# Multi-head attention with normalised queries, residual and a clipped sign-weight dense branch

A Trainium2 kernel in raw Bass, and a series of changes to it. Each change is traced through the code, then its result is given.

The kernel walks the batch in half steps of `DUOS` = 32 duos, eight heads at a time, with the sizes working out to `NA` = 2, `J` = 4, `UNITS` = 64 and `TILES` = 128. TensorE computes scores, weighted values, the score tiles for row maxima and, in `ahead` half steps, ten jobs of `AHEAD` that prepare the next batch. ScalarE takes exponentials and copies PSUM out, VectorE reduces maxima and statistics, GpSimd normalises, splits queries and adds the residual, and the Sync engine moves data. Scores and jobs share two `score_ps` tiles, and maxima share three `ring` banks. Every hand-over is ordered by a counting semaphore, and `tile` and `bank` make TensorE wait for the consumer of the previous user of the same buffer.

## The inputs

The reference program's inputs, by name, type and shape:

~~~text
L0_attn_queries: float32 [16, 1024, 256]
L0_attn_keys: float32 [1, 1024, 256]
L0_attn_values: float32 [1, 1024, 256]
L0_attn_Wq_w: float32 [256, 256]
L0_attn_Wq_b: float32 [256]
L0_attn_Wk_w: float32 [256, 256]
L0_attn_Wk_b: float32 [256]
L0_attn_Wv_w: float32 [256, 256]
L0_attn_Wv_b: float32 [256]
L0_ffn_weights: float32 [256, 256]
L0_ffn_scale: float32 [256]
L0_ffn_bias: float32 [256]
~~~

## The kernel

This version passes the check below.

~~~python
from contextlib import ExitStack
import concourse.bass as bass
from concourse import mybir
FP32 = mybir.dt.float32
BF16 = mybir.dt.bfloat16
FP32R = mybir.dt.float32r
ALU = mybir.AluOpType
ACT = mybir.ActivationFunctionType
AX = mybir.AxisListType
def attention_block(nc: bass.Bass, x, keys_t, values_t, wq_t, bq, wk_t, bk, wv_t, bv, wf_t, scale, bias, out):
    P = 128
    NB, S, H = x.shape
    T = keys_t.shape[1]
    NH = 16
    DH = H // NH
    EPS = 1e-5
    LIMIT = 100.0
    BANK = 512
    IC = H // P
    HALF = NH // 2
    GROUP = 4
    J = H * 4 // S * 4
    NST = S // P
    NTH = T // BANK
    NTC = T // P
    NA = S // BANK
    TERMS = (0, 0, 1)
    KTERMS = (0, 1, 0)
    KS = len(TERMS) * DH
    MROWS = 3
    KM = KS + MROWS
    SIDES = 2
    SIDE = P // SIDES
    PAIRS = HALF // SIDES
    LOADS = SIDES * 2 * len(TERMS) * 16
    QUADS = HALF // GROUP * NA * (NTC // 2)
    UNITS = QUADS * GROUP
    DUOS = UNITS // 2
    TILES = HALF * NST * NTH
    EXP_SCALE = float(DH) ** -0.5
    ctx = ExitStack()
    with ctx:
        def sb(name, shape, dt):
            return ctx.enter_context(nc.sbuf_tensor(name, shape, dt))
        def sem(name):
            return ctx.enter_context(nc.semaphore(name))
        recip_dram = nc.dram_tensor("recip", (HALF, S), FP32, kind="Internal").ap()
        kstack = sb("kstack", [P, NH // SIDES, T], FP32R)
        qstack = [sb(f"qstack{i}", [P, PAIRS, S], FP32R) for i in range(2)]
        kstack_f = kstack[:, :, :].bitcast(FP32)
        qstack_f = [q[:, :, :].bitcast(FP32) for q in qstack]
        vones = sb("vones", [P, NTC, NH, DH, 2], FP32)
        probs = sb("probs", [P, 2 * GROUP, 2 * BANK], FP32)
        parts = sb("parts", [P, 2, 2, S], FP32)
        parts_r = parts[:, :, :, :].bitcast(FP32R)
        proj = sb("proj", [P, 2, BANK], FP32)
        mrows = sb("mrows", [MROWS * HALF, S], FP32)
        xin = sb("xin", [P, NA, J, H], FP32)
        xn = sb("xn", [P, NA, J, H], FP32)
        xnT = sb("xnT", [P, NA, IC, BANK], FP32)
        dense = sb("dense", [P, NA, 2, BANK], FP32)
        base_new = sb("base_new", [P, NA, J * H], FP32)
        base_cur = sb("base_cur", [P, NA, J * H], FP32)
        taken = sb("taken", [P, 2, BANK], FP32)
        fin = sb("fin", [P, 2, S], FP32)
        wq_sb = sb("wq_sb", [P, IC, H], FP32)
        wf_sb = sb("wf_sb", [P, IC, H], FP32)
        bias_parts = sb("bias_parts", [3, H], BF16)
        bias_ones = sb("bias_ones", [3, P], BF16)
        sums = sb("sums", [HALF * S // P, P], FP32)
        ident = sb("ident", [P, P], FP32)
        identb = sb("identb", [P, P], BF16)
        mx = sb("mx", [P, NST, HALF, NTH], FP32)
        mneg = sb("mneg", [P, NST, HALF], FP32)
        mrest = sb("mrest", [P, NST, HALF], FP32)
        mparts = sb("mparts", [P, NST, SIDES, MROWS, PAIRS], BF16)
        stats = sb("stats", [P, NA, J, 6], FP32)
        meanvar = sb("meanvar", [P, NA, J, 2], FP32)
        rstd = sb("rstd", [P, NA, J], FP32)
        shift = sb("shift", [P, NA, J], FP32)
        newton = sb("newton", [P, J], FP32)
        varp = sb("varp", [P, J], FP32)
        const = sb("const", [P, 5], FP32)
        bq_sb = sb("bq_sb", [P, 2], FP32)
        bk_sb = sb("bk_sb", [P, 2], FP32)
        C_EPS, C_MHALF, C_3HALF, C_MONE, C_ONE = (const[:, i:i + 1] for i in range(5))
        ones_row = vones[0:1, 0, 0:HALF, :, 1]
        keys_sb = probs[:, 0:2, :]
        vals_sb = probs[:, 2:4, :]
        wk_sb = probs[:, 4, 0:BANK].rearrange("p (c o) -> p c o", c=IC)
        wv_sb = probs[:, 4, BANK:2 * BANK].rearrange("p (c o) -> p c o", c=IC)
        wft_sb = probs[:, 5, 0:BANK].rearrange("p (c o) -> p c o", c=IC)
        sign_sb = probs[:, 5, BANK:2 * BANK].rearrange("p (c o) -> p c o", c=IC)
        key_proj = [dense[:, a, :, :] for a in range(NTH)]
        key_parts = [base_cur[:, :, :], fin[:, :, :]]
        key_parts_r = [part.bitcast(FP32R) for part in key_parts]
        scale_row = probs[0:1, 6, 0:H]
        bv_row = probs[0:1, 6, H:2 * H]
        bias_row = probs[0:1, 6, 2 * H:3 * H]
        bias_hml = probs[0:1, 7, 0:2 * H].bitcast(BF16).rearrange("o (k c) -> o k c", c=H)
        score_ps = [ctx.enter_context(nc.psum_tensor(f"score_ps{i}", [P, 2 * BANK], FP32)) for i in range(2)]
        value_ps = ctx.enter_context(nc.psum_tensor("value_ps", [P, BANK], FP32))
        RING = 3
        ring = [ctx.enter_context(nc.psum_tensor(f"ring{i}", [P, BANK], FP32)) for i in range(RING)]
        s_id = sem("s_id")
        s_ones = sem("s_ones")
        s_wk = sem("s_wk")
        s_wv = sem("s_wv")
        s_wf = sem("s_wf")
        s_wq = sem("s_wq")
        s_kp = sem("s_kp")
        s_kr = sem("s_kr")
        s_kc = sem("s_kc")
        s_ks = sem("s_ks")
        s_kd = sem("s_kd")
        s_vp = sem("s_vp")
        s_vr = sem("s_vr")
        s_sc = sem("s_sc")
        s_bs = sem("s_bs")
        s_bd = sem("s_bd")
        s_sg = sem("s_sg")
        s_ws = sem("s_ws")
        s_xin = sem("s_xin")
        s_stats = sem("s_stats")
        s_mv = sem("s_mv")
        s_rc = sem("s_rc")
        s_rstd = sem("s_rstd")
        s_xn = sem("s_xn")
        s_xT = sem("s_xT")
        s_xTc = sem("s_xTc")
        s_q = sem("s_q")
        s_qr = sem("s_qr")
        s_qc = sem("s_qc")
        s_split = sem("s_split")
        s_load = [[sem(f"s_load{i}{g}") for g in range(2)] for i in range(2)]
        s_f = sem("s_f")
        s_dense = sem("s_dense")
        s_clip = sem("s_clip")
        s_nrm = sem("s_nrm")
        s_base = sem("s_base")
        s_badd = sem("s_badd")
        s_bcopy = sem("s_bcopy")
        s_mm = sem("s_mm")
        s_mx = sem("s_mx")
        s_mc = sem("s_mc")
        s_ms = sem("s_ms")
        s_mT = sem("s_mT")
        s_mrow = sem("s_mrow")
        s_rows = [sem(f"s_rows{i}") for i in range(2)]
        s_scores = sem("s_scores")
        s_probs = sem("s_probs")
        s_pv = sem("s_pv")
        s_taken = sem("s_taken")
        s_pack = sem("s_pack")
        s_keep = sem("s_keep")
        s_spread = sem("s_spread")
        s_gather = [sem(f"s_gather{i}") for i in range(2)]
        s_rec = sem("s_rec")
        s_norm = sem("s_norm")
        s_res = sem("s_res")
        s_out = sem("s_out")
        def wait(eng, s, value):
            if not (isinstance(value, int) and value <= 0):
                eng.wait_ge(s, value)
        def quad_of(q):
            return q // (NA * NTC // 2), q // (NTC // 2) % NA, q % (NTC // 2)
        def unit_of(u):
            g, a, tp = quad_of(u // GROUP)
            return 2 * g + u % 2, a, 2 * tp + u % GROUP // 2
        def ring_order(jobs, first):
            return [(*job, (first + n) % RING) for n, job in enumerate(jobs)]
        AHEAD = ([("turn", a, 0) for a in range(NA)] + [("project", a, i) for a in range(NA) for i in range(2)]
                 + [("dense", a, i) for a in range(NA) for i in range(2)])
        AHEAD_DUOS = [1, 3, 5, 7, 10, 12, 15, 18, 21, 24]
        LEAD = 48
        ROWS_DUO = 22
        RECIP_UNIT = 14
        KEY_JOBS = ring_order([(n // 2, n % 2) for n in range(2 * NTH)], 0)
        SCALE_BANK = len(KEY_JOBS) % RING
        VALUE_JOBS = ring_order([(n,) for n in range(NTC // 2)], len(KEY_JOBS) + 1)
        assert (len(KEY_JOBS) + 1 + len(VALUE_JOBS)) % RING == 0 and LEAD % RING == 0
        assert (TILES + 1) % RING == 0 and (len(AHEAD) + UNITS) % 2 == 0 and TILES == 4 * DUOS
        assert (TILES - LEAD) // 4 < ROWS_DUO
        def duo_maxima(d):
            return [(LEAD + 4 * d + k, (4 * d + k + (d > ROWS_DUO)) % RING) for k in range(4)]
        ROWS_BANK = 4 * (ROWS_DUO + 1) % RING
        def duo_job(d):
            return (AHEAD[AHEAD_DUOS.index(d)], AHEAD_DUOS.index(d)) if d in AHEAD_DUOS else (None, None)
        def score_tile(u, ahead):
            return (u + (sum(2 * d + 1 <= u for d in AHEAD_DUOS) if ahead else 0)) % 2
        def place(b, hh, n):
            if n >= TILES:
                if hh == 1 and isinstance(b, int) and b == NB - 1:
                    return None
                b, hh, n = (b, 1, n - TILES) if hh == 0 else (b + 1, 0, n - TILES)
            pair, st, th, side = n // (SIDES * NST * NTH), n // (SIDES * NTH) % NST, n // SIDES % NTH, n % SIDES
            return b, hh, side, pair, st, th
        def run(eng, half_step):
            half_step(0, 0, True, None, None, True, False)
            half_step(0, 1, True, (0, 0), None, False, True)
            with eng.Fori(1, NB - 1) as b:
                half_step(b, 0, True, (b - 1, 1), (b - 1, 0), True, False)
                half_step(b, 1, True, (b, 0), (b - 1, 1), False, True)
            half_step(NB - 1, 0, True, (NB - 2, 1), (NB - 2, 0), False, False)
            half_step(NB - 1, 1, True, (NB - 1, 0), (NB - 2, 1), False, False)
            half_step(NB, 0, False, (NB - 1, 1), (NB - 1, 0), False, False)
            half_step(NB, 1, False, None, (NB - 1, 1), False, False)
        block = ctx.enter_context(nc.Block())
        @block.sync
        def _(sp):
            def load_x(b):
                sp.dma_start(xin[:, :, :, :], x[b].rearrange("(a p j) c -> p a j c", p=P, j=J)).then_inc(s_xin, 16)
            def stack_keys(oc):
                for side in range(SIDES):
                    for r, term in enumerate(KTERMS):
                        row = side * SIDE + r * DH
                        sp.dma_start(kstack_f[row:row + DH, oc * PAIRS:(oc + 1) * PAIRS, :],
                                     key_parts[term][side * SIDE:(side + 1) * SIDE, oc, :]).then_inc(s_kd, 16)
            def fixed(value):
                return value if isinstance(value, int) else sp.to_reg(value)
            def pack_sums(b, hh):
                first, second = fixed((b * 4 + hh * 2 + 2) * 32), fixed((b * 4 + hh * 2 + 2) * 32)
                sp.wait_ge(s_gather[0], first)
                sp.wait_ge(s_gather[1], second)
                sp.dma_start(sums[:, :], fin[0:P:DH, 1, :]).then_inc(s_pack, 16)
            def spread_reciprocals(b, hh):
                sp.wait_ge(s_rec, b * 2 + hh + 1)
                sp.dma_start(recip_dram.rearrange("h (c s) -> (h c) s", s=P), sums[:, :]).then_inc(s_keep, 16)
                sp.wait_ge(s_keep, (b * 2 + hh + 1) * 16)
                sp.dma_start(fin[:, 1, :], recip_dram.unsqueeze(1).broadcast_to([HALF, DH, S])).then_inc(s_spread, 16)
            def load_queries(b, hh, g):
                for side in range(SIDES):
                    for pair in (2 * g, 2 * g + 1):
                        for r, term in enumerate(TERMS):
                            row = side * SIDE + r * DH
                            sp.dma_start(qstack_f[hh][row:row + DH, pair, :],
                                         parts[side * SIDE + pair:(side + 1) * SIDE:PAIRS, term, hh, :]
                                         ).then_inc(s_load[hh][g], 16)
            def gather(b, hh, a):
                before, now = fixed((b * 2 + hh) * 16), fixed(b * 8 + hh * 4 + a + 1)
                if a == 0:
                    wait(sp, s_out, before)
                sp.wait_ge(s_taken, now)
                g = a // NA
                for side in range(SIDES):
                    row = side * SIDE + g * 2 * DH
                    sp.dma_start(fin[row:row + 2 * DH, :, (a % NA) * BANK:(a % NA + 1) * BANK],
                                 taken[side * SIDE:(side + 1) * SIDE, a % 2, :]).then_inc(s_gather[a % 2], 16)
            load_x(0)
            sp.dma_start(wk_sb, wk_t.rearrange("(c p) o -> p c o", p=P)).then_inc(s_wk, 16)
            sp.dma_start(bk_sb[:, :], bk).then_inc(s_wk, 16)
            sp.dma_start(keys_sb, keys_t.rearrange("(c p) t -> p c t", p=P)).then_inc(s_wk, 16)
            sp.dma_start(wft_sb, wf_t.rearrange("(c p) o -> p c o", p=P)).then_inc(s_wf, 16)
            sp.dma_start(scale_row, scale).then_inc(s_wf, 16)
            sp.dma_start(bias_row, bias).then_inc(s_wf, 16)
            sp.dma_start(wq_sb[:, :, :], wq_t.rearrange("(c p) o -> p c o", p=P)).then_inc(s_wq, 16)
            sp.dma_start(bq_sb[:, :], bq).then_inc(s_wq, 16)
            sp.dma_start(vals_sb, values_t.rearrange("(c p) t -> p c t", p=P)).then_inc(s_wv, 16)
            sp.dma_start(wv_sb, wv_t.rearrange("(c p) o -> p c o", p=P)).then_inc(s_wv, 16)
            sp.dma_start(bv_row, bv).then_inc(s_wv, 16)
            sp.wait_ge(s_bs, 4)
            sp.dma_start(bias_parts[:, :], bias_hml[:, 0:3, :]).then_inc(s_bd, 16)
            sp.wait_ge(s_ks, NA)
            sp.wait_ge(s_ones, 3)
            for oc in range(2):
                stack_keys(oc)
            sp.wait_ge(s_split, NA)
            load_queries(0, 0, 0)
            sp.wait_ge(s_kd, 2 * SIDES * len(KTERMS) * 16)
            def scored(b, hh, units):
                now = fixed((b * 2 + hh) * UNITS + units)
                sp.wait_ge(s_scores, now)
            def half_step(b, hh, now, att, last, prep, ahead):
                if now:
                    if last:
                        scored(*last, UNITS)
                    load_queries(b, hh, 1)
                if last:
                    gather(*last, 3)
                    pack_sums(*last)
                if prep:
                    sp.wait_ge(s_badd, b * 4 + 4)
                    load_x(b + 1)
                if last:
                    spread_reciprocals(*last)
                    fb, fh = last
                    result = out[fb].rearrange("(f p j) c -> f p (j c)", f=2, p=P)[fh]
                    sp.wait_ge(s_res, fb * 2 + fh + 1)
                    sp.dma_start(result, fin[:, 1, :]).then_inc(s_out, 16)
                if now and hh == 1:
                    sp.wait_ge(s_badd, b * 4 + 4)
                    sp.dma_start(base_cur[:, :, :], base_new[:, :, :]).then_inc(s_bcopy, 16)
                if att:
                    gather(*att, 0)
                if now and hh == 0:
                    if att:
                        scored(*att, UNITS // 2)
                    load_queries(b, 1, 0)
                if ahead:
                    sp.wait_ge(s_split, b * NA + 2 * NA)
                    scored(*att, UNITS // 2)
                    load_queries(b + 1, 0, 0)
                if att:
                    gather(*att, 1)
                if now:
                    sp.wait_ge(s_mrow, b * 2 + hh + 1)
                    for side in range(SIDES):
                        sp.dma_start(qstack_f[hh][side * SIDE + KS:side * SIDE + KM, :, :],
                                     mrows[side * MROWS * PAIRS:(side + 1) * MROWS * PAIRS, :]
                                     ).then_inc(s_rows[hh], 16)
                if att:
                    gather(*att, 2)
            run(sp, half_step)
            sp.wait_ge(s_out, NB * 2 * 16)
        @block.tensor
        def _(pe):
            users, tile_users = [], []
            def bank(b, n, s, per, k, shift=0):
                if len(users) >= RING:
                    s0, per0, k0, shift0 = users[-RING]
                    wait(pe, s0, (b + shift0) * per0 + k0)
                assert n == len(users) % RING
                users.append((s, per, k, shift))
                return ring[n]
            def tile(b, n, s, per, k, shift=0):
                if len(tile_users) >= 2:
                    s0, per0, k0, shift0 = tile_users[-2]
                    wait(pe, s0, (b + shift0) * per0 + k0)
                assert n == len(tile_users) % 2
                tile_users.append((s, per, k, shift))
                return score_ps[n]
            def scores(b, hh, att, u, to):
                pair, a, tc = unit_of(u)
                ab, ah = att
                if u == 0:
                    pe.wait_ge(s_rows[ah], ab * 32 + 32)
                ps = tile(b, to, s_probs, 2 * UNITS, (hh - 1) * UNITS + u + 1)
                for side in range(SIDES):
                    rows = slice(side * SIDE, side * SIDE + KM)
                    mm = pe.matmul(ps[:, side * BANK:(side + 1) * BANK],
                                   kstack[rows, ah * PAIRS + pair, tc * P:(tc + 1) * P],
                                   qstack[ah][rows, pair, a * BANK:(a + 1) * BANK], start=True, stop=True)
                mm.then_inc(s_scores, 1)
            def weigh(b, hh, q, c):
                g, a, tp = quad_of(q)
                if c == 0:
                    pe.wait_ge(s_probs, b * 2 * UNITS + hh * UNITS + GROUP * (q + 1))
                    if tp == 0:
                        wait(pe, s_taken, b * 8 + hh * 4 + q // 4)
                for h4 in range(GROUP):
                    side, j = h4 // 2, h4 % 2
                    mm = pe.matmul(value_ps[h4 * 32:(h4 + 1) * 32, :],
                                   vones[:, 2 * tp + c, hh * HALF + side * PAIRS + 2 * g + j, :, :],
                                   probs[:, q % 2 * GROUP + c * 2 + j, side * BANK:(side + 1) * BANK],
                                   start=(tp == 0 and c == 0), stop=(tp == NTC // 2 - 1 and c == 1))
                if c == 1:
                    mm.then_inc(s_pv, 1)
            def maxima(b, hh, n, to):
                where = place(b, hh, n)
                if where is None:
                    assert to == len(users) % RING
                    users.append(users[-RING])
                    return
                nb, nh, side, pair, st, th = where
                if n % (TILES // 2) == 0:
                    pe.wait_ge(s_load[nh][pair // 2], nb * LOADS + LOADS)
                rows = slice(side * SIDE, side * SIDE + KS)
                ps = bank(b, to, s_mx, 2 * TILES, hh * TILES + n + 1)
                pe.matmul(ps[:, :], qstack[nh][rows, pair, st * P:(st + 1) * P],
                          kstack[rows, nh * PAIRS + pair, th * BANK:(th + 1) * BANK],
                          start=True, stop=True).then_inc(s_mm, 1)
            def turn_maxima(b, hh, to):
                ps = bank(b, to, s_mrow, 2, hh + 1)
                pe.wait_ge(s_ms, b * 2 + hh + 1)
                rows = ps[0:MROWS * HALF, :].bitcast(BF16)
                for st in range(NST):
                    mm = pe.transpose(rows[:, st * P:(st + 1) * P], mparts[:, st, :, :, :], identb[:, :])
                mm.then_inc(s_mT, 1)
            def next_batch(b, kind, a, i, to):
                if kind == "turn":
                    ps = tile(b, to, s_xTc, 2, a + 1, 1)
                    pe.wait_ge(s_xn, (b + 1) * NA + a + 1)
                    for ic in range(IC):
                        for j in range(J):
                            mm = pe.transpose(ps[:, ic * BANK + j * P:ic * BANK + (j + 1) * P],
                                              xn[:, a, j, ic * P:(ic + 1) * P], ident[:, :])
                    mm.then_inc(s_xT, 1)
                elif kind == "project":
                    ps = tile(b, to, s_qr, 4, a * 2 + i + 1, 1)
                    pe.wait_ge(s_xTc, (b + 1) * NA + a + 1)
                    for ic in range(IC):
                        mm = pe.matmul(ps[:, 0:BANK], wq_sb[:, ic, i * P:(i + 1) * P], xnT[:, a, ic, :],
                                       start=(ic == 0), stop=(ic == IC - 1))
                    mm.then_inc(s_q, 1)
                else:
                    ps = tile(b, to, s_dense, 4, a * 2 + i + 1, 1)
                    for j in range(2):
                        dst = ps[:, j * H:(j + 1) * H]
                        pe.matmul(dst, bias_ones[:, :], bias_parts[:, :], start=True, stop=False)
                        for ic in range(IC):
                            col = (i * 2 + j) * P
                            mm = pe.matmul(dst, xnT[:, a, ic, col:col + P], wf_sb[:, ic, :],
                                           start=False, stop=(ic == IC - 1))
                    mm.then_inc(s_f, 1)
            pe.wait_ge(s_wk, 48)
            for n, (a, oc, to) in enumerate(KEY_JOBS):
                ps = bank(-1, to, s_kr, 0, n + 1)
                for ic in range(IC):
                    mm = pe.matmul(ps[:, :], wk_sb[:, ic, oc * P:(oc + 1) * P],
                                   keys_sb[:, ic, a * BANK:(a + 1) * BANK],
                                   start=(ic == 0), stop=(ic == IC - 1))
                mm.then_inc(s_kp, 1)
            pe.wait_ge(s_id, 6)
            pe.wait_ge(s_wf, 48)
            ps = bank(-1, SCALE_BANK, s_ws, 0, 1)
            pe.matmul(ps[:, 0:H], ones_row, scale_row, start=True, stop=True).then_inc(s_sc, 1)
            pe.wait_ge(s_wq, 32)
            for n, job in enumerate(AHEAD):
                if job == ("dense", 0, 0):
                    pe.wait_ge(s_bd, 16)
                    pe.wait_ge(s_ones, 3)
                    pe.wait_ge(s_ws, 1)
                next_batch(-1, *job, n % 2)
            pe.wait_ge(s_wv, 48)
            for n, to in VALUE_JOBS:
                ps = bank(-1, to, s_vr, 0, n + 1)
                for i in range(2):
                    tc = 2 * n + i
                    dst = ps[:, i * H:(i + 1) * H]
                    pe.matmul(dst, ones_row, bv_row, start=True, stop=False)
                    for ic in range(IC):
                        mm = pe.matmul(dst, vals_sb[:, ic, tc * P:(tc + 1) * P], wv_sb[:, ic, :],
                                       start=False, stop=(ic == IC - 1))
                mm.then_inc(s_vp, 1)
            pe.wait_ge(s_kd, 2 * SIDES * len(KTERMS) * 16)
            for n in range(LEAD):
                maxima(-1, 1, TILES + n, n % RING)
            def half_step(b, hh, now, att, last, prep, ahead):
                if hh == 0:
                    users[-RING:] = [(s, per, k, shift - 1) for s, per, k, shift in users[-RING:]]
                    tile_users[-2:] = [(s, per, k, shift - 1) for s, per, k, shift in tile_users[-2:]]
                for d in range(DUOS):
                    most = duo_maxima(d)
                    job, n = duo_job(d)
                    if att:
                        scores(b, hh, att, 2 * d, score_tile(2 * d, ahead))
                    if ahead and job:
                        next_batch(b, *job, (2 * d + 1 + n) % 2)
                    if att:
                        scores(b, hh, att, 2 * d + 1, score_tile(2 * d + 1, ahead))
                    if now:
                        for n, to in most[:2]:
                            maxima(b, hh, n, to)
                    if last if d < 2 else att:
                        weigh(*(last if d < 2 else att), (d // 2 - 1) % QUADS, d % 2)
                    if now:
                        for n, to in most[2:]:
                            maxima(b, hh, n, to)
                        if d == ROWS_DUO:
                            turn_maxima(b, hh, ROWS_BANK)
            run(pe, half_step)
        @block.scalar
        def _(act):
            def exponentials(b, hh, u, src):
                q = u // GROUP
                if u % GROUP == 0:
                    wait(act, s_pv, b * 2 * QUADS + hh * QUADS + q - 1)
                act.wait_ge(s_scores, b * 2 * UNITS + hh * UNITS + u + 1)
                nc.scalar.activation(probs[:, q % 2 * GROUP + u % GROUP, :], score_ps[src][:, :],
                                     ACT.Exp, scale=EXP_SCALE).then_inc(s_probs, 1)
            def take(b, hh, a):
                wait(act, s_gather[a % 2], (b * 4 + hh * 2 + a // 2) * 32)
                act.wait_ge(s_pv, b * 2 * QUADS + hh * QUADS + 4 * a + 4)
                nc.scalar.activation(taken[:, a % 2, :], value_ps[:, :], ACT.Copy).then_inc(s_taken, 1)
            def take_rows(b, hh):
                act.wait_ge(s_mT, b * 2 + hh + 1)
                wait(act, s_rows[1 - hh], (b + hh) * 32)
                nc.scalar.activation(mrows[:, :], ring[ROWS_BANK][0:MROWS * HALF, :].bitcast(BF16),
                                     ACT.Copy).then_inc(s_mrow, 1)
            def take_job(b, kind, a, i, src):
                if kind == "turn":
                    wait(act, s_f, (b + 1) * 4)
                    act.wait_ge(s_xT, (b + 1) * NA + a + 1)
                    nc.scalar.activation(xnT[:, a, :, :], score_ps[src][:, :].rearrange("p (c s) -> p c s", c=IC),
                                         ACT.Copy).then_inc(s_xTc, 1)
                elif kind == "project":
                    if i == 0:
                        wait(act, s_split, (b + 1) * NA + a)
                    act.wait_ge(s_q, (b + 1) * 4 + a * 2 + i + 1)
                    nc.scalar.activation(proj[:, i, :], score_ps[src][:, 0:BANK], ACT.Relu,
                                         bias=bq_sb[:, i:i + 1]).then_inc(s_qr, 1)
                else:
                    if a == 0 and i == 0:
                        wait(act, s_badd, (b + 1) * 4)
                    act.wait_ge(s_f, (b + 1) * 4 + a * 2 + i + 1)
                    nc.scalar.activation(dense[:, a, i, :], score_ps[src][:, 0:BANK], ACT.Copy).then_inc(s_dense, 1)
            act.wait_ge(s_wk, 48)
            for n, (a, oc, src) in enumerate(KEY_JOBS):
                act.wait_ge(s_kp, n + 1)
                nc.scalar.activation(key_proj[a][:, oc, :], ring[src][:, :], ACT.Relu,
                                     bias=bk_sb[:, oc:oc + 1]).then_inc(s_kr, 1)
            act.wait_ge(s_wq, 32)
            for n, job in enumerate(AHEAD):
                if job == ("dense", 0, 0):
                    act.wait_ge(s_ks, NTH)
                take_job(-1, *job, n % 2)
            act.wait_ge(s_id, 6)
            for n, src in VALUE_JOBS:
                act.wait_ge(s_vp, n + 1)
                nc.scalar.activation(vones[:, 2 * n:2 * n + 2, :, :, 0],
                                     ring[src][:, :].rearrange("p (i h d) -> p i h d", i=2, d=DH),
                                     ACT.Relu).then_inc(s_vr, 1)
            def half_step(b, hh, now, att, last, prep, ahead):
                for d in range(DUOS):
                    job, n = duo_job(d)
                    if att:
                        exponentials(*att, 2 * d, score_tile(2 * d, ahead))
                    if ahead and job:
                        take_job(b, *job, (2 * d + 1 + n) % 2)
                    if att:
                        exponentials(*att, 2 * d + 1, score_tile(2 * d + 1, ahead))
                    if last and d == 1:
                        take(*last, 3)
                    if att and d % 8 == 1 and d > 1:
                        take(*att, d // 8 - 1)
                    if now and d == ROWS_DUO:
                        take_rows(b, hh)
            run(act, half_step)
        @block.vector
        def _(dve):
            def reduce_bank(b, hh, n, src):
                where = place(b, hh, n)
                if where is None:
                    return
                side, pair, st, th = where[2:]
                h = side * PAIRS + pair
                dve.wait_ge(s_mm, b * 2 * TILES + hh * TILES + n + 1)
                nc.vector.tensor_reduce(mx[:, st, h, th:th + 1], ring[src][:, :], AX.X, ALU.max).then_inc(s_mx, 1)
            def split_maxima(b, hh):
                step = b * 8 + hh * 4
                dve.wait_ge(s_mx, b * 2 * TILES + (hh + 1) * TILES)
                nc.vector.tensor_reduce(mneg[:, :, :], mx[:, :, :, :], AX.X, ALU.max, negate=True).then_inc(s_mc, 1)
                whole, rest = (m[:, :, :].rearrange("p t (s i) -> p t s i", s=SIDES) for m in (mneg, mrest))
                term = [mparts[:, :, :, k, :] for k in range(MROWS)]
                wait(dve, s_mT, b * 2 + hh)
                dve.wait_ge(s_mc, step + 1)
                nc.vector.tensor_copy(term[0], whole).then_inc(s_mc, 1)
                dve.wait_ge(s_mc, step + 2)
                nc.vector.tensor_tensor(rest, whole, term[0], ALU.subtract).then_inc(s_mc, 1)
                dve.wait_ge(s_mc, step + 3)
                nc.vector.tensor_copy(term[1], rest).then_inc(s_mc, 1)
                dve.wait_ge(s_mc, step + 4)
                nc.vector.tensor_tensor(term[2], rest, term[1], ALU.subtract).then_inc(s_ms, 1)
            def statistics(b, a, j):
                if (a, j) == (0, 0):
                    dve.wait_ge(s_xin, (b + 1) * 16 + 16)
                nc.vector.bn_stats(stats[:, a, j, :], xin[:, a, j, :]).then_inc(s_stats, 1)
            def aggregate(a, j):
                nc.vector.bn_aggr(meanvar[:, a, j, :], stats[:, a, j, :]).then_inc(s_mv, 1)
            def reciprocals(b, hh):
                dve.wait_ge(s_pack, (b * 2 + hh + 1) * 16)
                nc.vector.reciprocal(sums[:, :], sums[:, :]).then_inc(s_rec, 1)
            def split_keys(a):
                high, low = (part[:, :, a * BANK:(a + 1) * BANK] for part in key_parts_r)
                dve.wait_ge(s_kr, 2 * a + 2)
                nc.vector.tensor_copy(high, key_proj[a]).then_inc(s_kc, 1)
                dve.wait_ge(s_kc, a + 1)
                nc.vector.tensor_tensor(low, key_proj[a], key_parts[0][:, :, a * BANK:(a + 1) * BANK],
                                        ALU.subtract).then_inc(s_ks, 1)
            nc.vector.memset(bias_ones[:, :], 1.0).then_inc(s_ones, 1)
            nc.vector.memset(kstack_f[:, 0:PAIRS, :], 1.0).then_inc(s_ones, 1)
            ROW_TILES = [(a, j) for a in range(NA) for j in range(J)]
            for a, j in ROW_TILES:
                statistics(-1, a, j)
            dve.wait_ge(s_stats, len(ROW_TILES))
            for a, j in ROW_TILES:
                aggregate(a, j)
            dve.wait_ge(s_wf, 48)
            nc.vector.tensor_scalar(sign_sb, wft_sb, 0.0, 2.0, ALU.is_ge, ALU.mult).then_inc(s_sg, 1)
            parts_bf = [bias_hml[:, k, :] for k in range(3)]
            nc.vector.tensor_copy(parts_bf[0], bias_row).then_inc(s_bs, 1)
            dve.wait_ge(s_bs, 1)
            nc.vector.tensor_tensor(bias_row, bias_row, parts_bf[0], ALU.subtract).then_inc(s_bs, 1)
            dve.wait_ge(s_bs, 2)
            nc.vector.tensor_copy(parts_bf[1], bias_row).then_inc(s_bs, 1)
            dve.wait_ge(s_bs, 3)
            nc.vector.tensor_tensor(parts_bf[2], bias_row, parts_bf[1], ALU.subtract).then_inc(s_bs, 1)
            dve.wait_ge(s_sg, 1)
            nc.vector.tensor_scalar(sign_sb, sign_sb, 1.0, None, ALU.subtract).then_inc(s_sg, 1)
            dve.wait_ge(s_sg, 2)
            dve.wait_ge(s_sc, 1)
            scale_ps = ring[SCALE_BANK][:, 0:H]
            for ic in range(IC):
                ins = nc.vector.tensor_tensor(wf_sb[:, ic, :], scale_ps, sign_sb[:, ic, :], ALU.mult)
            ins.then_inc(s_ws, 1)
            for a in range(NTH):
                split_keys(a)
            dve.wait_ge(s_ks, NTH)
            for n in range(LEAD):
                reduce_bank(-1, 1, TILES + n, n % RING)
            def half_step(b, hh, now, att, last, prep, ahead):
                for d in range(DUOS):
                    if prep and d == 17:
                        dve.wait_ge(s_stats, (b + 2) * 8)
                    if now:
                        for n, src in duo_maxima(d):
                            reduce_bank(b, hh, n, src)
                            if n == TILES - 1:
                                split_maxima(b, hh)
                    if last and d == RECIP_UNIT // 2:
                        reciprocals(*last)
                    if prep and 9 <= d < 17:
                        statistics(b, *ROW_TILES[d - 9])
                    if prep and 17 <= d < 21:
                        for a, j in ROW_TILES[2 * (d - 17):2 * (d - 17) + 2]:
                            aggregate(a, j)
            run(dve, half_step)
        @block.gpsimd
        def _(pool):
            def tt(dst, in0, in1, op):
                return nc.gpsimd.tensor_tensor(dst, in0, in1, op)
            ones_block = C_ONE.broadcast_to([P, 2 * BANK]).rearrange("p (o s) -> p o s", o=2)
            def root(b, a):
                step = (b + 1) * 16 + a * 8
                small = [c.broadcast_to([P, J]) for c in (C_EPS, C_MHALF, C_3HALF, C_MONE)]
                eps, mhalf, threehalf, mone = small
                r, m = rstd[:, a, :], shift[:, a, :]
                pool.wait_ge(s_mv, (b + 1) * 8 + 4 * a + 4)
                tt(varp[:, :], meanvar[:, a, :, 1], eps, ALU.add).then_inc(s_rc, 1)
                pool.wait_ge(s_rc, step + 1)
                tt(r, varp[:, :], mhalf, ALU.pow).then_inc(s_rc, 1)
                pool.wait_ge(s_rc, step + 2)
                tt(newton[:, :], r, r, ALU.mult).then_inc(s_rc, 1)
                pool.wait_ge(s_rc, step + 3)
                tt(newton[:, :], newton[:, :], varp[:, :], ALU.mult).then_inc(s_rc, 1)
                pool.wait_ge(s_rc, step + 4)
                tt(newton[:, :], newton[:, :], mhalf, ALU.mult).then_inc(s_rc, 1)
                pool.wait_ge(s_rc, step + 5)
                tt(newton[:, :], newton[:, :], threehalf, ALU.add).then_inc(s_rc, 1)
                pool.wait_ge(s_rc, step + 6)
                tt(r, r, newton[:, :], ALU.mult).then_inc(s_rc, 1)
                pool.wait_ge(s_rc, step + 7)
                tt(m, meanvar[:, a, :, 0], mone, ALU.mult).then_inc(s_rc, 1)
                pool.wait_ge(s_rc, step + 8)
                tt(m, m, r, ALU.mult).then_inc(s_rstd, 1)
            def normalise(b, a):
                if a == 0:
                    wait(pool, s_base, (b + 1) * NA)
                    wait(pool, s_xT, (b + 1) * NA)
                pool.wait_ge(s_rstd, (b + 1) * NA + a + 1)
                tt(xn[:, a, 0, :], xin[:, a, 0, :], rstd[:, a, 0:1].broadcast_to([P, H]), ALU.mult).then_inc(s_nrm, 1)
                pool.wait_ge(s_nrm, (b + 1) * NA + a + 1)
                tt(xn[:, a, 0, :], xn[:, a, 0, :], shift[:, a, 0:1].broadcast_to([P, H]), ALU.add)
                for j in range(1, J):
                    ins = nc.gpsimd.tensor_scalar(xn[:, a, j, :], xin[:, a, j, :], rstd[:, a, j:j + 1],
                                                  shift[:, a, j:j + 1], ALU.mult, ALU.add)
                ins.then_inc(s_xn, 1)
            def split_queries(b, a):
                if a == 0:
                    for hh in range(2):
                        for g in range(2):
                            wait(pool, s_load[hh][g], (b + 1) * LOADS)
                cols = slice(a * BANK, (a + 1) * BANK)
                pool.wait_ge(s_qr, (b + 1) * 4 + a * 2 + 2)
                tt(parts_r[:, 0, :, cols], proj[:, :, :], ones_block, ALU.mult).then_inc(s_qc, 1)
                pool.wait_ge(s_qc, (b + 1) * 2 + a + 1)
                tt(parts_r[:, 1, :, cols], proj[:, :, :], parts[:, 0, :, cols], ALU.subtract).then_inc(s_split, 1)
            def base(b):
                wait(pool, s_bcopy, (b + 1) * 16)
                for a in range(NA):
                    pool.wait_ge(s_xn, (b + 1) * NA + a + 1)
                    pool.wait_ge(s_dense, (b + 1) * 4 + 2 * a + 1)
                    tt(base_new[:, a, :], xin[:, a, :, :].rearrange("p j c -> p (j c)"),
                       xn[:, a, :, :].rearrange("p j c -> p (j c)"), ALU.add).then_inc(s_base, 1)
                    for i in range(2):
                        k = (b + 1) * 4 + a * 2 + i + 1
                        nc.gpsimd.tensor_scalar(dense[:, a, i, :], dense[:, a, i, :], LIMIT, -LIMIT,
                                                ALU.min, ALU.max).then_inc(s_clip, 1)
                        if i == 0:
                            pool.wait_ge(s_base, (b + 1) * NA + a + 1)
                            pool.wait_ge(s_dense, k + 1)
                        pool.wait_ge(s_clip, k)
                        part = base_new[:, a, i * BANK:(i + 1) * BANK]
                        tt(part, part, dense[:, a, i, :], ALU.add).then_inc(s_badd, 1)
            def finish(b, hh):
                pool.wait_ge(s_spread, (b * 2 + hh + 1) * 16)
                tt(fin[:, 0, :], fin[:, 0, :], fin[:, 1, :], ALU.mult).then_inc(s_norm, 1)
                pool.wait_ge(s_norm, b * 2 + hh + 1)
                pool.wait_ge(s_bcopy, b * 16 + 16)
                tt(fin[:, 1, :].rearrange("p (a q j) -> p a q j", a=NA, j=J),
                   base_cur[:, hh, :].rearrange("p (a q j) -> p a q j", a=NA, j=J),
                   fin[:, 0, :].rearrange("p (a j q) -> p a q j", a=NA, j=J), ALU.add).then_inc(s_res, 1)
            nc.gpsimd.memset(kstack_f[:, PAIRS:, :], 1.0).then_inc(s_ones, 1)
            for i, value in enumerate((EPS, -0.5, 1.5, -1.0, 1.0)):
                ins = nc.gpsimd.memset(const[:, i:i + 1], value)
            ins.then_inc(s_id, 1)
            nc.gpsimd.memset(ident[:, :], 0.0).then_inc(s_id, 1)
            nc.gpsimd.memset(identb[:, :], 0.0).then_inc(s_id, 1)
            nc.gpsimd.memset(vones[:, :, :, :, 1], 1.0).then_inc(s_id, 1)
            pool.wait_ge(s_id, 4)
            for m in (ident, identb):
                nc.gpsimd.affine_select(out=m[:, :], in_=m[:, :], compare_op=ALU.not_equal, fill=1.0, base=0,
                                        pattern=[[-1, P]], channel_multiplier=1).then_inc(s_id, 1)
            for a in range(NA):
                root(-1, a)
            for a in range(NA):
                normalise(-1, a)
            for a in range(NA):
                split_queries(-1, a)
            base(-1)
            def half_step(b, hh, now, att, last, prep, ahead):
                if ahead:
                    split_queries(b, 0)
                if last:
                    finish(*last)
                if prep:
                    for a in range(NA):
                        root(b, a)
                    for a in range(NA):
                        normalise(b, a)
                if ahead:
                    split_queries(b, 1)
                    base(b)
            run(pool, half_step)
def kernel(**inputs):
    import numpy as np
    import concourse.bacc as bacc
    from concourse.bass_utils import run_bass_kernel_spmd as run
    def head_order(a):
        return a.reshape(4, 4, 16, *a.shape[1:]).swapaxes(1, 2).reshape(a.shape)
    g = {k.removeprefix("L0_"): np.asarray(v) for k, v in inputs.items()}
    arrays = {
        "x": g["attn_queries"],
        "keys_t": g["attn_keys"][0].T,
        "values_t": g["attn_values"][0].T,
        "wq_t": head_order(g["attn_Wq_w"]).T,
        "bq": head_order(g["attn_Wq_b"]).reshape(2, 128).T,
        "wk_t": head_order(g["attn_Wk_w"]).T,
        "bk": head_order(g["attn_Wk_b"]).reshape(2, 128).T,
        "wv_t": g["attn_Wv_w"].T,
        "bv": g["attn_Wv_b"].reshape(1, 256),
        "wf_t": g["ffn_weights"].T,
        "scale": g["ffn_scale"].reshape(1, 256),
        "bias": g["ffn_bias"].reshape(1, 256),
    }
    arrays = {k: np.ascontiguousarray(v) for k, v in arrays.items()}
    nc = bacc.Bacc("TRN2", target_bir_lowering=False, num_devices=1)
    args = [nc.dram_tensor(k, v.shape, mybir.dt.from_np(v.dtype), kind="ExternalInput").ap() for k, v in arrays.items()]
    out = nc.dram_tensor("out", g["attn_queries"].shape, FP32, kind="ExternalOutput").ap()
    attention_block(nc, *args, out)
    return run(nc, [arrays], core_ids=[0]).results[0]["out"]
~~~

## The check

Each version is built for the chip and then run in the instruction-level simulator with its race detector on. The run must end, and the outputs must be finite and agree with the reference within bounds. A version can fail by a data race (a PSUM bank conflict among them), a semaphore race, a deadlock, NaN or inf, wrong values, a read of memory that it has not written, or a refusal by the build. The simulator fills memory that was never written with NaN and refuses most reads of bytes that still belong to an earlier tile.

## Change 1, to the kernel above

~~~diff
--- before.py
+++ after.py
@@ -187,7 +187,7 @@
         def duo_job(d):
             return (AHEAD[AHEAD_DUOS.index(d)], AHEAD_DUOS.index(d)) if d in AHEAD_DUOS else (None, None)
         def score_tile(u, ahead):
-            return (u + (sum(2 * d + 1 <= u for d in AHEAD_DUOS) if ahead else 0)) % 2
+            return (u + (sum(d < u // 2 for d in AHEAD_DUOS) if ahead else 0)) % 2
         def place(b, hh, n):
             if n >= TILES:
                 if hh == 1 and isinstance(b, int) and b == NB - 1:
@@ -441,13 +441,9 @@
                     tile_users[-2:] = [(s, per, k, shift - 1) for s, per, k, shift in tile_users[-2:]]
                 for d in range(DUOS):
                     most = duo_maxima(d)
-                    job, n = duo_job(d)
                     if att:
-                        scores(b, hh, att, 2 * d, score_tile(2 * d, ahead))
-                    if ahead and job:
-                        next_batch(b, *job, (2 * d + 1 + n) % 2)
-                    if att:
-                        scores(b, hh, att, 2 * d + 1, score_tile(2 * d + 1, ahead))
+                        for u in (2 * d, 2 * d + 1):
+                            scores(b, hh, att, u, score_tile(u, ahead))
                     if now:
                         for n, to in most[:2]:
                             maxima(b, hh, n, to)
@@ -458,6 +454,9 @@
                             maxima(b, hh, n, to)
                         if d == ROWS_DUO:
                             turn_maxima(b, hh, ROWS_BANK)
+                    job, n = duo_job(d)
+                    if ahead and job:
+                        next_batch(b, *job, (2 * d + 2 + n) % 2)
             run(pe, half_step)
         @block.scalar
         def _(act):
@@ -512,19 +511,18 @@
                                      ACT.Relu).then_inc(s_vr, 1)
             def half_step(b, hh, now, att, last, prep, ahead):
                 for d in range(DUOS):
-                    job, n = duo_job(d)
                     if att:
-                        exponentials(*att, 2 * d, score_tile(2 * d, ahead))
-                    if ahead and job:
-                        take_job(b, *job, (2 * d + 1 + n) % 2)
-                    if att:
-                        exponentials(*att, 2 * d + 1, score_tile(2 * d + 1, ahead))
+                        for u in (2 * d, 2 * d + 1):
+                            exponentials(*att, u, score_tile(u, ahead))
                     if last and d == 1:
                         take(*last, 3)
                     if att and d % 8 == 1 and d > 1:
                         take(*att, d // 8 - 1)
                     if now and d == ROWS_DUO:
                         take_rows(b, hh)
+                    job, n = duo_job(d)
+                    if ahead and job:
+                        take_job(b, *job, (2 * d + 2 + n) % 2)
             run(act, half_step)
         @block.vector
         def _(dve):
@@ -600,8 +598,6 @@
                 reduce_bank(-1, 1, TILES + n, n % RING)
             def half_step(b, hh, now, att, last, prep, ahead):
                 for d in range(DUOS):
-                    if prep and d == 17:
-                        dve.wait_ge(s_stats, (b + 2) * 8)
                     if now:
                         for n, src in duo_maxima(d):
                             reduce_bank(b, hh, n, src)
@@ -669,17 +665,16 @@
                 wait(pool, s_bcopy, (b + 1) * 16)
                 for a in range(NA):
                     pool.wait_ge(s_xn, (b + 1) * NA + a + 1)
-                    pool.wait_ge(s_dense, (b + 1) * 4 + 2 * a + 1)
                     tt(base_new[:, a, :], xin[:, a, :, :].rearrange("p j c -> p (j c)"),
                        xn[:, a, :, :].rearrange("p j c -> p (j c)"), ALU.add).then_inc(s_base, 1)
+                for a in range(NA):
                     for i in range(2):
-                        k = (b + 1) * 4 + a * 2 + i + 1
+                        if i == 0:
+                            pool.wait_ge(s_base, (b + 1) * NA + a + 1)
+                        pool.wait_ge(s_dense, (b + 1) * 4 + a * 2 + i + 1)
                         nc.gpsimd.tensor_scalar(dense[:, a, i, :], dense[:, a, i, :], LIMIT, -LIMIT,
                                                 ALU.min, ALU.max).then_inc(s_clip, 1)
-                        if i == 0:
-                            pool.wait_ge(s_base, (b + 1) * NA + a + 1)
-                            pool.wait_ge(s_dense, k + 1)
-                        pool.wait_ge(s_clip, k)
+                        pool.wait_ge(s_clip, (b + 1) * 4 + a * 2 + i + 1)
                         part = base_new[:, a, i * BANK:(i + 1) * BANK]
                         tt(part, part, dense[:, a, i, :], ALU.add).then_inc(s_badd, 1)
             def finish(b, hh):
~~~

The change moves `next_batch` and `take_job` to the end of each duo, adjusts `score_tile` to match, drops the Vector wait on `s_stats`, and splits `base` into two loops with later `s_dense` waits. Two things are to be checked: whether every `bn_aggr` reads `stats` only after the `bn_stats` writes have landed, and whether `scores`, `next_batch`, `exponentials` and `take_job` agree on the `score_ps` tile.

In a `prep` half step `statistics` issues eight `bn_stats` at duos 9 to 16, and `aggregate` reads two slices per duo at duos 17 to 20. The closest pair is the last slice, written at duo 16 and read at duo 20. Four `reduce_bank` calls per duo put sixteen `tensor_reduce` instructions between them on the Vector queue.

TensorE now issues units `2 * d` and `2 * d + 1`, then the job, and ScalarE consumes in the same order. Ahead of unit `u` stand `u` units and the jobs of duos below `u // 2`. Ahead of job `n` stand `2 * d + 2` units and `n` jobs. Units 2 and 3 take tiles 0 and 1, the first turn 0, units 4 and 5 take 1 and 0, units 6 and 7 take 1 and 0, the second turn 1. Producer and consumer use equal indices, and `tile` waits for the consumer two users back, so the tiles agree.

Verdict: it passes the check.

Result: the version passed the check.

## Change 2, on top of change 1

~~~diff
--- before.py
+++ after.py
@@ -136,7 +136,6 @@
         s_f = sem("s_f")
         s_dense = sem("s_dense")
         s_clip = sem("s_clip")
-        s_nrm = sem("s_nrm")
         s_base = sem("s_base")
         s_badd = sem("s_badd")
         s_bcopy = sem("s_bcopy")
@@ -608,6 +607,8 @@
                     if prep and 9 <= d < 17:
                         statistics(b, *ROW_TILES[d - 9])
                     if prep and 17 <= d < 21:
+                        if d == 17:
+                            dve.wait_ge(s_stats, (b + 2) * 8)
                         for a, j in ROW_TILES[2 * (d - 17):2 * (d - 17) + 2]:
                             aggregate(a, j)
             run(dve, half_step)
@@ -644,10 +645,7 @@
                     wait(pool, s_base, (b + 1) * NA)
                     wait(pool, s_xT, (b + 1) * NA)
                 pool.wait_ge(s_rstd, (b + 1) * NA + a + 1)
-                tt(xn[:, a, 0, :], xin[:, a, 0, :], rstd[:, a, 0:1].broadcast_to([P, H]), ALU.mult).then_inc(s_nrm, 1)
-                pool.wait_ge(s_nrm, (b + 1) * NA + a + 1)
-                tt(xn[:, a, 0, :], xn[:, a, 0, :], shift[:, a, 0:1].broadcast_to([P, H]), ALU.add)
-                for j in range(1, J):
+                for j in range(J):
                     ins = nc.gpsimd.tensor_scalar(xn[:, a, j, :], xin[:, a, j, :], rstd[:, a, j:j + 1],
                                                   shift[:, a, j:j + 1], ALU.mult, ALU.add)
                 ins.then_inc(s_xn, 1)
~~~

The change folds the first row tile of `normalise` into the `tensor_scalar` loop, removes `s_nrm`, and adds a Vector wait on `s_stats` directly before the first `aggregate`. Two things are to be checked: whether the `s_xn` increment on the last `tensor_scalar` covers all `J` slices of `xn`, and whether the `s_stats` count `(b + 2) * 8` covers every `statistics` write that `aggregate` reads.

`normalise` now issues four `tensor_scalar` instructions for each `a`, one per slice `xn[:, a, j, :]`. They write disjoint slices, and none reads another's output, so no wait is needed among them. `ins` is the one for `j` = 3, and it alone raises `s_xn`. The Trainium skill, page "GPSIMD Engine Reference", says that each core starts an instruction only after its own share of the preceding one, and that an instruction completes when all eight cores have finished. The increment thus covers slices 0 to 3. The transposes and `base` both wait for `(b + 1) * NA + a + 1`.

The startup loop raises `s_stats` by 8. Each `prep` half step adds 8 more at duos 9 to 16, so the total after batch step `b` is `(b + 2) * 8`: 16 for `b` = 0. The wait is issued at duo 17, after all eight `bn_stats` on the same queue, so it can always be met. It stands ahead of the first `aggregate`, and the full count covers the slices read at duos 17 to 20.

Verdict: it passes the check.

Result: the version passed the check.

## Change 3, on top of change 1

~~~diff
--- before.py
+++ after.py
@@ -478,7 +478,7 @@
                                      ACT.Copy).then_inc(s_mrow, 1)
             def take_job(b, kind, a, i, src):
                 if kind == "turn":
-                    wait(act, s_f, (b + 1) * 4)
+                    wait(act, s_f, (b + 1) * 4 + a * 2)
                     act.wait_ge(s_xT, (b + 1) * NA + a + 1)
                     nc.scalar.activation(xnT[:, a, :, :], score_ps[src][:, :].rearrange("p (c s) -> p c s", c=IC),
                                          ACT.Copy).then_inc(s_xTc, 1)
@@ -598,6 +598,8 @@
                 reduce_bank(-1, 1, TILES + n, n % RING)
             def half_step(b, hh, now, att, last, prep, ahead):
                 for d in range(DUOS):
+                    if prep and d == 17:
+                        dve.wait_ge(s_stats, (b + 2) * 8)
                     if now:
                         for n, src in duo_maxima(d):
                             reduce_bank(b, hh, n, src)
@@ -665,16 +667,17 @@
                 wait(pool, s_bcopy, (b + 1) * 16)
                 for a in range(NA):
                     pool.wait_ge(s_xn, (b + 1) * NA + a + 1)
+                    pool.wait_ge(s_dense, (b + 1) * 4 + 2 * a + 1)
                     tt(base_new[:, a, :], xin[:, a, :, :].rearrange("p j c -> p (j c)"),
                        xn[:, a, :, :].rearrange("p j c -> p (j c)"), ALU.add).then_inc(s_base, 1)
-                for a in range(NA):
                     for i in range(2):
+                        k = (b + 1) * 4 + a * 2 + i + 1
+                        nc.gpsimd.tensor_scalar(dense[:, a, i, :], dense[:, a, i, :], LIMIT, -LIMIT,
+                                                ALU.min, ALU.max).then_inc(s_clip, 1)
                         if i == 0:
                             pool.wait_ge(s_base, (b + 1) * NA + a + 1)
-                        pool.wait_ge(s_dense, (b + 1) * 4 + a * 2 + i + 1)
-                        nc.gpsimd.tensor_scalar(dense[:, a, i, :], dense[:, a, i, :], LIMIT, -LIMIT,
-                                                ALU.min, ALU.max).then_inc(s_clip, 1)
-                        pool.wait_ge(s_clip, (b + 1) * 4 + a * 2 + i + 1)
+                            pool.wait_ge(s_dense, k + 1)
+                        pool.wait_ge(s_clip, k)
                         part = base_new[:, a, i * BANK:(i + 1) * BANK]
                         tt(part, part, dense[:, a, i, :], ALU.add).then_inc(s_badd, 1)
             def finish(b, hh):
~~~

The change adds `a * 2` to the `s_f` count awaited by the "turn" branch of `take_job`, adds a Vector `s_stats` wait at `d == 17`, and puts `base` back in one loop. Two things are to be checked: whether each `clip` in `base` follows the `s_dense` increment for its slice of `dense`, and whether the awaited `s_f` count is reachable before TensorE needs `s_xTc`.

ScalarE raises `s_dense` once per dense job, in the order of `a` and `i`. `base` waits for `(b + 1) * 4 + 2 * a + 1` before the clip of `i` = 0. After that clip it waits for `k + 1`, which is the count of `i` = 1. Each clip follows the increment of its own slice of `dense`, so this place holds.

At startup `b` is -1. For the turn with `a` = 0 the awaited `s_f` is 0 and `wait` issues nothing. For `a` = 1 it is 0 * 4 + 2 = 2. Only dense jobs raise `s_f`, and `AHEAD` lists two turns, then four projects, then the dense jobs at positions 6 to 9.

TensorE issues both turns and project (0, 0), whose tile needs `s_xTc` at 1. Project (0, 1) reuses the tile of the second turn, so `tile` waits for `s_xTc` at 2. That second increment belongs to the ScalarE copy standing behind the `s_f` wait. ScalarE needs two dense jobs, TensorE needs that copy before it reaches them, and neither advances.

Verdict: it deadlocks.

Result: the version deadlocked.

~~~text
DeadlockException: Deadlock detected!
simulate(): machine quiescent with 21 timeline(s) still parked — deadlock:
  core 0 I-529: parked on SemWait { wait: SyncWait { sync_type: semaphore, id: 125, ant_name: Some("s_xTc"), wait_mode: sem_ge_imm, wait_value: Some(2), wait_reg: None }, receive_overhead_ns: 12 }
  core 0 I-5308: parked on SemWait { wait: SyncWait { sync_type: semaphore, id: 134, ant_name: Some("s_f"), wait_mode: sem_ge_imm, wait_value: Some(2), wait_reg: None }, receive_overhead_ns: 4 }
  core 0 I-6772: parked on SemWait { wait: SyncWait { sync_type: semaphore, id: 141, ant_name: Some("s_mm"), wait_mode: sem_ge_imm, wait_value: Some(1), wait_reg: None }, receive_overhead_ns: 7 }
[cut]
~~~

## Change 4, on top of change 2

~~~diff
--- before.py
+++ after.py
@@ -477,7 +477,7 @@
                                      ACT.Copy).then_inc(s_mrow, 1)
             def take_job(b, kind, a, i, src):
                 if kind == "turn":
-                    wait(act, s_f, (b + 1) * 4)
+                    wait(act, s_f, (b + 1) * 4 + a * 2)
                     act.wait_ge(s_xT, (b + 1) * NA + a + 1)
                     nc.scalar.activation(xnT[:, a, :, :], score_ps[src][:, :].rearrange("p (c s) -> p c s", c=IC),
                                          ACT.Copy).then_inc(s_xTc, 1)
~~~

The change adds `a * 2` to the `s_f` count that the "turn" branch of `take_job` awaits before it writes `xnT`. Two things are to be checked: whether the "dense" jobs that raise `s_f` to that count can be issued without the `s_xTc` increment that follows the wait, and whether all earlier matmul reads of `xnT[:, a, :, :]` have finished when it is overwritten.

Both engines walk `AHEAD` in list order: turn 0, turn 1, four projects, four dense jobs. In the startup pass `b` is -1, so the wait becomes `a * 2`: nothing for turn 0 and `s_f` at 2 for turn 1. `s_f` starts at 0, and its only increments are the last matmuls of the dense jobs, at positions 6 to 9.

On TensorE, project (0, 1) at position 3 is the fourth user of the two `score_ps` tiles. Its `tile` call waits for the consumer of turn 1, which is `s_xTc` at (-1 + 1) * 2 + 2 = 2. Turn 0 supplied one increment. The other belongs to the `xnT[:, 1, :, :]` activation, which ScalarE holds behind `s_f`. Positions 6 and 7, which would supply the two counts, lie behind position 3 on TensorE, so the two waits close a circle.

As to the overwrite, nothing has read `xnT` before startup. In later batches the count `(b + 1) * 4` already includes all four dense jobs of the preceding one, and the added term only raises it. The reads are safe, but startup never finishes.

Verdict: it deadlocks.

Result: the version deadlocked.

~~~text
DeadlockException: Deadlock detected!
simulate(): machine quiescent with 23 timeline(s) still parked — deadlock:
  core 0 I-529: parked on SemWait { wait: SyncWait { sync_type: semaphore, id: 125, ant_name: Some("s_xTc"), wait_mode: sem_ge_imm, wait_value: Some(2), wait_reg: None }, receive_overhead_ns: 12 }
  core 0 I-5308: parked on SemWait { wait: SyncWait { sync_type: semaphore, id: 134, ant_name: Some("s_f"), wait_mode: sem_ge_imm, wait_value: Some(2), wait_reg: None }, receive_overhead_ns: 4 }
  core 0 I-6772: parked on SemWait { wait: SyncWait { sync_type: semaphore, id: 140, ant_name: Some("s_mm"), wait_mode: sem_ge_imm, wait_value: Some(1), wait_reg: None }, receive_overhead_ns: 7 }
[cut]
~~~

## Change 5, on top of change 1

~~~diff
--- before.py
+++ after.py
@@ -598,6 +598,8 @@
                 reduce_bank(-1, 1, TILES + n, n % RING)
             def half_step(b, hh, now, att, last, prep, ahead):
                 for d in range(DUOS):
+                    if prep and d == 17:
+                        dve.wait_ge(s_stats, (b + 2) * 8)
                     if now:
                         for n, src in duo_maxima(d):
                             reduce_bank(b, hh, n, src)
@@ -665,16 +667,17 @@
                 wait(pool, s_bcopy, (b + 1) * 16)
                 for a in range(NA):
                     pool.wait_ge(s_xn, (b + 1) * NA + a + 1)
+                    pool.wait_ge(s_dense, (b + 1) * 4 + 2 * a + 1)
                     tt(base_new[:, a, :], xin[:, a, :, :].rearrange("p j c -> p (j c)"),
                        xn[:, a, :, :].rearrange("p j c -> p (j c)"), ALU.add).then_inc(s_base, 1)
-                for a in range(NA):
                     for i in range(2):
+                        k = (b + 1) * 4 + a * 2 + i + 1
+                        nc.gpsimd.tensor_scalar(dense[:, a, i, :], dense[:, a, i, :], LIMIT, -LIMIT,
+                                                ALU.min, ALU.max).then_inc(s_clip, 1)
                         if i == 0:
                             pool.wait_ge(s_base, (b + 1) * NA + a + 1)
-                        pool.wait_ge(s_dense, (b + 1) * 4 + a * 2 + i + 1)
-                        nc.gpsimd.tensor_scalar(dense[:, a, i, :], dense[:, a, i, :], LIMIT, -LIMIT,
-                                                ALU.min, ALU.max).then_inc(s_clip, 1)
-                        pool.wait_ge(s_clip, (b + 1) * 4 + a * 2 + i + 1)
+                            pool.wait_ge(s_dense, k + 1)
+                        pool.wait_ge(s_clip, k)
                         part = base_new[:, a, i * BANK:(i + 1) * BANK]
                         tt(part, part, dense[:, a, i, :], ALU.add).then_inc(s_badd, 1)
             def finish(b, hh):
~~~

The change adds a Vector wait on `s_stats` ahead of the `reduce_bank` calls at `d == 17`, and merges the two loops of `base` into one with an earlier `s_dense` wait. Two things are to be checked: whether every slice of `dense` is clipped only after its own `s_dense` increment, and whether the `s_stats` count equals the `statistics` issued by that point in each batch.

ScalarE raises `s_dense` four times per batch, with count `(b + 1) * 4 + a * 2 + i + 1` for slice `dense[:, a, i, :]`. In the merged loop, `(b + 1) * 4 + 2 * a + 1` is awaited before the `base_new` add, which puts the clip of `i` = 0 behind its slice. The wait for `k + 1` after that clip is exactly the count of `i` = 1. The add into `part` then waits for `s_clip` at `k`, and the `s_base` wait at `i` = 0 covers both halves of `base_new[:, a, :]`. Of the semaphores that `base` raises, the dense jobs of a batch wait only for `s_badd` at `(b + 1) * 4`, the adds of the preceding batch, so the earlier `s_dense` wait closes no circle.

`s_stats` gets 8 from the startup loop and 8 in every `prep` half step, one at each of duos 9 to 16. At the top of duo 17 the number issued is `(b + 2) * 8`, or 16 for `b` = 0, which equals the awaited value. The wait depends only on instructions already ahead of it on the Vector queue, so the later `reduce_bank` calls are not cut off.

Verdict: it passes the check.

Result: the version passed the check.
